# A change to a kernel

A Trainium2 kernel in raw Bass. Each change is traced through the code before it is run; then its result is given, and at the end why.

## The inputs

From the reference program:

~~~python
kernel_name = 'mk_decoder_preln_d1_seqx_r4_9ad3fe'
~~~

The reference program's inputs, by name, type and shape:

~~~text
x: float32 [16, 128, 256]
ctx_1024: float32 [16, 128, 256]
L0_attn_latent_w: float32 [256, 72]
L0_attn_latent_b: float32 [72]
L0_attn_Wd_w: float32 [16, 256, 72]
L0_attn_Wd_b: float32 [16, 72]
L0_attn_out_w: float32 [1152, 256]
L0_attn_out_b: float32 [256]
L0_xattn_w: float32 [1, 1, 256]
L0_xattn_u: float32 [1, 1, 256]
L0_ffn_router_w: float32 [8, 256]
L0_ffn_w_gate: float32 [8, 512, 256]
L0_ffn_w_up: float32 [8, 512, 256]
L0_ffn_w_down: float32 [8, 256, 512]
~~~

## The kernel

This version passes the check below. Parts that the changes do not touch are left out, as marked.

~~~python
import numpy as np
import concourse.bass as bass
from concourse import mybir
from contextlib import ExitStack
B, T, C = 16, 128, 256
H, L = 16, 72
NE, F = 8, 512
GB = 4
NG = B // GB
NU = NG * 16
EPS = 1e-5
TN = B * T
TW = 256
CAP = TN + TW
HW = 128
NT = (2 * TN + NE * (TW - 1)) // TW
NBIG = 2 * TN // TW
NREST = NT - NBIG
PHASES = [-(-(2 * (TN * 3 // 4) - NE * (TW - 1)) // TW), NT]
NX = 4
NQ = L // 8
NB = 2
NK = B // NB
PAIRED = 5
UNITS = ([(k, NB * k + i, hq) for k in range(PAIRED) for hq in range(4) for i in range(NB)]
         + [(k, NB * k + i, hq) for k in range(PAIRED, NK) for i in range(NB) for hq in range(4)])
PER = 4 * NB
PARTS_Q = ((0, 2), (2, 4), (4, 6), (6, 8), (8, 9))
# ... lines 29 to 31 left out
def packed_upto(b):
    return 1 + max(packing(n)[0] for n, u in enumerate(UNITS) if u[1] == b)
# ... lines 34 to 46 left out
    return sum(parts_of(i) for i in range(max(j, 0)))
def unit(j, n=0):
    return 2 * j + n if j < NBIG else 2 * NBIG + j - NBIG
def gathered(j):
# ... lines 51 to 60 stand in the diff
S.6 w8.0.0.1 w8.0.0.2 Y.3 w8.0.0.3 xb.2 xb.3 xb.0 T.4 w1.1.0
S.7 T.5 wa.0.0 Y.4
S.8 N.6 N.7 q.2.0 wb.0.0
S.9 T.6 bn.1.2.0.0 w6.0.1 Y.5 w7.0.1 w8.0.1.0 q.2.1 bn.1.2.0.2
S.10 kt.1 T.7 Y.6 q.2.2 N.8 w2.1.0 w3.1.0 Y.7 T.8 N.9 agg.1.2.0.4 rs.1.2.0.4
S.11 va.1 bn.1.3.0.0 ctx.2 vb.1 bn.1.3.0.2
S.12 Y.8 N.10 N.11 w4.1.0 w5.1.0 T.9 agg.1.3.0.4 xb.1 rs.1.3.0.4 w8.0.1.1 w8.0.1.2 w1.1.1 q.2.3 Y.9 N.12 T.10
S.13 w8.0.1.3 wa.0.1
S.14 O.0.0 T.11 Y.10 q.2.4 N.13 wb.0.1 w6.1.0
S.15 O.0.1 T.12 Y.11 w7.1.0 w8.1.0.0 N.14 N.15 Y.12 w2.1.1 O.0.2 T.13
S.16 nmb.1.2.0.4 w3.1.1 w4.1.1 q.3.0 w5.1.1 Y.13 O.0.3 T.14
S.17 w8.1.0.1 q.3.1 N.16 Y.14 O.1.0 O.1.1 w8.1.0.2 w8.1.0.3 w1.2.0 wa.1.0 T.15
S.18 N.17
S.19 T.16 q.3.2 N.18 Y.15 O.1.2 Y.16 xn.1.2.0.0 xn.1.2.0.2 wb.1.0 w6.1.1 w7.1.1 add.0 T.17 w8.1.1.0 O.1.3 tx.1.2.0.4.0 q.3.3 N.19 w2.2.0 T.18
S.20 Y.17
S.21 w3.2.0 w4.2.0 N.20 ctx.3 N.21 tx.1.2.0.4.1 T.19
S.22 w5.2.0 Y.18 w1.2.1 w8.1.1.1 O.2.0 kt.2 q.3.4 N.22 T.20 Y.19 w8.1.1.2 w8.1.1.3
S.23 va.2 vb.2 O.2.1 T.21 Y.20 wa.1.1
S.24 q.4.0 wb.1.1 Y.21 T.22 O.2.2 xb.4 w6.2.0 N.23
S.25 w7.2.0 w8.2.0.0
S.26 q.4.1 xb.5 N.24 Y.22 w2.2.1 T.23 O.2.3 w3.2.1 O.3.0 O.3.1 O.3.2 O.3.3 w4.2.1 w5.2.1 N.25 N.26 add.1 T.24
S.27 Y.23 bn.2.0.0.0 bn.2.0.0.2 agg.2.0.0.4 rs.2.0.0.4 q.4.2 N.27 Y.24 w1.3.0 T.25 q.4.3 nr.0.0.4 sig.0.0.0 w8.2.0.1
S.28 Y.25 w8.2.0.2 x2.0.0.0.0 T.26 sig.0.0.2 w8.2.0.3 wa.2.0 q.4.4
S.29 O.4.0 N.28 Y.26 T.27 x2.0.0.2.0 N.29 out.0.0.4
S.30 O.4.1 bn.3.0.0.0 bn.3.0.0.2 agg.3.0.0.4 wb.2.0 w6.2.1 Y.27 rs.3.0.0.4 T.28
S.31 O.4.2 O.4.3 T.29 nmb.3.0.0.4 xn.3.0.0.0 w7.2.1 w8.2.1.0 xn.3.0.0.2 xd.0.0.4 Y.28
S.32 N.30 w2.3.0 q.5.0 Y.29 N.31 N.32 tx.3.0.0.4.0 w3.3.0 T.30
S.33 O.5.0 w4.3.0 w5.3.0 w1.3.1 q.5.1 Y.30 O.5.1 w8.2.1.1 tx.3.0.0.4.1 w8.2.1.2 T.31
S.34 w8.2.1.3 lg.0.0.4.0 lg.0.0.4.2 Y.31 T.32 lgc.0.0.4 N.33 N.34
S.35 q.5.2 r1.0.0.4 r2.0.0.4 ra.0.0.4 O.5.2 add.2 nmb.1.3.0.4 O.5.3 N.35 T.33 Y.32 xn.1.3.0.0 xn.1.3.0.2 wa.2.1
S.36 r3.0.0.4 rw.0.0.4 r4.0.0.4.0.0 Y.33 N.36 T.34
S.37 q.5.3 Y.34 tx.1.3.0.4.0 T.35 wb.2.1 w6.3.0 w7.3.0
S.38 w8.3.0.0 q.5.4 N.37 N.38 O.6.0 tx.1.3.0.4.1 r4.0.0.4.0.2 Y.35 T.36 O.6.1 O.6.2 w2.3.1 w3.3.1 w8.3.0.1
S.39 r4.0.0.4.1.0 w8.3.0.2 q.6.0 Y.36 T.37
S.40 w4.3.1 O.6.3 r4.0.0.4.1.2 N.39 xb.6 N.40 xb.7 kt.3 O.7.0 Y.37 T.38
S.41 bn.2.1.0.0
S.42 T.39 q.6.1 Y.38
S.43 Y.39 O.7.1 T.40 w5.3.1 N.41 w8.3.0.3 wa.3.0 N.42 O.7.2 O.7.3 q.6.2 add.3 bn.2.1.0.2 agg.2.1.0.4 rs.2.1.0.4 va.3 Y.40 vb.3 N.43 T.41
S.44 nr.1.0.4 T.42 sig.1.0.0 x2.1.0.0.0 sig.1.0.2 x2.1.0.2.0 q.6.3 Y.41 out.1.0.4 wb.3.0 w6.3.1
S.45 N.44 T.43 O.8.0 O.8.1 bn.3.1.0.0 bn.3.1.0.2
S.46 N.45 Y.42 q.6.4 agg.3.1.0.4 O.8.2 O.8.3 rs.3.1.0.4 Y.43 T.44 nmb.3.1.0.4 xn.3.1.0.0 xn.3.1.0.2
S.47 w7.3.1 N.46 w8.3.1.0 O.9.0 O.9.1 O.9.2 Y.44
S.48 add.4 xd.1.0.4 O.9.3 N.47 T.45 tx.3.1.0.4.0 O.10.0 O.10.1 N.48 T.46 w8.3.1.1 w8.3.1.2 w8.3.1.3 q.7.0 Y.45 tx.3.1.0.4.1
S.49 q.7.1 O.10.2 Y.46 lg.1.0.4.0 T.47 lg.1.0.4.2 lgc.1.0.4 O.10.3 wa.3.1 N.49 r1.1.0.4 Y.47 wb.3.1
S.50 r2.1.0.4 T.48 q.7.2
S.51 ra.1.0.4 r3.1.0.4 rw.1.0.4 r4.1.0.4.0.0 T.49
S.52 Y.48 N.50 q.7.3 Y.49 N.51 r4.1.0.4.0.2 O.11.0 O.11.1 N.52 add.5 O.11.2 O.11.3 T.50 r4.1.0.4.1.0 bn.2.2.0.0
S.53 T.51 Y.50
S.54 bn.2.2.0.2 agg.2.2.0.4 q.7.4 T.52 Y.51
S.55 rs.2.2.0.4 nr.2.0.4 N.53 N.54 Y.52 sig.2.0.0 x2.2.0.0.0 sig.2.0.2 x2.2.0.2.0 T.53
S.56 N.55 O.12.0 O.12.1 bn.3.2.0.0 bn.3.2.0.2 agg.3.2.0.4 T.54
S.57 Y.53 O.12.2 rs.3.2.0.4 nmb.3.2.0.4 O.12.3 xn.3.2.0.0 Y.54 xn.3.2.0.2 N.56 T.55 xd.2.0.4 tx.3.2.0.4.0 Y.55 T.56 tx.3.2.0.4.1
S.58 N.57
S.59 lg.2.0.4.0 out.2.0.4 N.58 lg.2.0.4.2 T.57 lgc.2.0.4 r4.1.0.4.1.2 r1.2.0.4 r2.2.0.4
S.60 O.13.0 O.13.1 N.59 ra.2.0.4 r3.2.0.4 N.60 Y.56 rw.2.0.4 O.13.2 r4.2.0.4.0.0 T.58
# ... lines 116 to 137 left out
def schedule():
    order = [(name, *map(int, a)) for name, *a in (w.split(".") for w in STEPS.split())]
# ... lines 140 to 142 left out
    def split_w(j, k):
        if j < NBIG:
            emit("sw", j, k)
            if j + 2 < NBIG:
                emit("lw", j + 2, k)
            elif j + 3 < NT:
                emit("lw", j + 3, k)
# ... lines 150 to 156 left out
    for j in range(10, NBIG):
# ... lines 158 to 168 left out
        if j == NBIG - 3:
            for k in range(3):
                emit("lw", NBIG, k)
        if j == NBIG - 1:
            for k in range(6):
                emit("lw", NBIG + 3 + k // 3, k % 3)
    for j in range(NBIG, NT):
# ... lines 176 to 182 left out
        if j == NBIG:
            for k in range(6):
                emit("lw", NBIG + 5 + k // 3, k % 3)
    result(NT - 1)
    return order
class Waits:
    def __init__(self, eng):
        self.eng, self.met = eng, {}
    def wait_ge(self, sem, value):
# ... lines 192 to 198 stand in the diff
    ALU = mybir.AluOpType
    ACT = mybir.ActivationFunctionType
    AX = mybir.AxisListType
# ... lines 202 to 206 left out
    def xt_count(*s):
        return sum(z[0] == "tx" and z[1] == s[1] and place[z] <= place[s] for z in place)
# ... lines 209 to 212 left out
    ctx = ExitStack()
    with ctx:
        def sb(name, shape, dt=fp32, stack=ctx):
            return stack.enter_context(nc.sbuf_tensor(name, shape, dt))
        def sem(name):
            return ctx.enter_context(nc.semaphore(name))
        X = sb("X", [128, B, C])
        XN = sb("XN", [128, GB, C])
        EX = sb("EX", [128, GB, C])
        WK = [sb(f"WK{i}", [128, GB, C]) for i in range(2)]
# ... lines 223 to 240 left out
        Wd = sb("Wd", [128, 2, 2, NQ, 128], f32r, s1)
        KT = [sb(f"KT{i}", [L, 512], fp32, s1) for i in range(2)]
        V = [sb(f"V{i}", [128, GB, L], fp32, s1) for i in range(2)]
        qP = sb("qP", [128, NQ, 128 * NB], fp32, s1)
        qT = [sb(f"qT{i}", [L, H, 128 * NB], fp32, s1) for i in range(2)]
        EB = [sb(f"EB{i}", [128, 4, 128], fp32, s1) for i in range(3)]
        PT = [sb(f"PT{i}", [128, 512], fp32, s1) for i in range(2)]
        ZT = [sb(f"ZT{i}", [L, 4, 128 * NB], fp32, s1) for i in range(2)]
        maskr = sb("maskr", [128, 4, 128], f32r, s1)
        identr = sb("identr", [128, 128], f32r, s1)
        zP = [sb(f"zP{i}", [128, NQ, 128 * NB], fp32, s1) for i in range(2)]
        Ow = sb("Ow", [128, NQ, C], fp32, s1)
        Lw = sb("Lw", [128, 2, 2, L], f32r, s1)
        s1.close()
        xnTs = [xnTa, xnTb]
        def ow_head(h):
            return qT[0][:, (h + 4) % H, :]
# ... lines 258 to 267 left out
        Y = [sb(f"Y{i}", [128, 2, C]) for i in range(2)]
# ... lines 269 to 271 left out
        P = [ctx.enter_context(nc.psum_tensor(f"P{i}", [128, 512], fp32)) for i in range(6)]
        PO = ctx.enter_context(nc.psum_tensor("PO", [128, 2, 512], fp32))
        quarters = PO[:, :, :].rearrange("p a (h c) -> p (a h) c", h=2)
        QB, SB, PTB, YB, TR = P[0], [P[1], P[2]], P[3], P[4], P[5]
        GP, UP, TG = [P[0], P[1]], [P[2], P[3]], P[4]
        off = [0]
        def piece(n):
            off[0] += n
            return small[:, off[0] - n:off[0]]
        nm = piece(4)
        mv1 = piece(32).rearrange("p (b s) -> p b s", s=2)
        st = piece(24).rearrange("p (b s) -> p b s", s=6)
        rs1 = piece(16)
        ve = piece(16)
        mv2 = piece(8).rearrange("p (b s) -> p b s", s=2)
        rs2 = piece(4)
        nr = piece(4)
        mr = piece(4)
        NM = [piece(4) for _ in range(3)]
# ... lines 291 to 297 stand in the diff
        rwf = piece(16)
        rt = piece(14 * 32).rearrange("p (n b e) -> p n b e", n=14, e=NE)
        io = piece(32).rearrange("p (b e) -> p b e", e=NE)
        ios = piece(32).rearrange("p (b e) -> p b e", e=NE)
        obb = piece(256)
        RUN = piece(NE)
        ecap = piece(NE)
        jio = piece(NT)
        big = piece(NT * NE).rearrange("p (j e) -> p j e", e=NE)
        big2 = piece(NT * NE).rearrange("p (j e) -> p j e", e=NE)
        pl = piece(16 * NE).rearrange("p (n e) -> p n e", e=NE)
        pj = piece(8 * NT).rearrange("p (n j) -> p n j", j=NT)
        nhalf = piece(4)
        N2 = 2 * NE
        NB2 = NBIG - PHASES[0]
        bigr = [piece(NT * N2).rearrange("p (j e) -> p j e", e=N2) for _ in range(2)]
        pr = piece(7 * N2).rearrange("p (n e) -> p n e", e=N2)
        rem, twos = piece(NE), piece(NE)
        scal = piece(2)
        pos, half = piece(NT), piece(NT)
# ... lines 318 to 324 stand in the diff
        pad = EX[:, 3, 0:144].rearrange("p (a c) -> p a c", c=2)
        xv = x.rearrange("b t c -> t b c")
        ov = out.rearrange("b t c -> t b c")
# ... lines 328 to 342 left out
        s_cpool, s_cact, s_cdve = sem("pool_constants"), sem("act_constants"), sem("dve_constants")
        s_nhalf, s_zero, s_d0, s_padset, s_rowset = sem("power_set"), sem("arena_zeroed"), sem("d0_filled"), sem("padding_set"), sem("zero_row_set")
        s_vown, s_gown = sem("dve_own"), sem("pool_own")
        s_bn, s_ve, s_rstd, s_nmb, s_xn = sem("bn_done"), sem("var_ready"), sem("rstd_ready"), sem("shift_ready"), sem("xn_ready")
        s_tx, s_txhi, s_txlo, s_xt3 = sem("xn_transposed"), sem("xt_hi"), sem("xt_lo"), sem("xt3_ready")
# ... lines 348 to 354 stand in the diff
        s_Y, s_z = sem("mixed"), sem("zt_ready")
        s_zd = [sem(f"z_packed{i}") for i in range(2)]
        s_zh = [[sem(f"z_packed_half{i}{j}") for j in range(2)] for i in range(2)]
        s_owh = sem("ow_by_head_loaded")
# ... lines 359 to 375 left out
        s_dn, s_y, s_acc = sem("down"), sem("y_ready"), sem("y_added")
        s_ws = [[sem(f"rest_w_loaded{i}_{k}") for k in range(3)] for i in range(NREST)]
        s_gts = sem("rest_rows_copied")
# ... lines 379 to 386 stand in the diff
        tr2_free, last2 = {}, None
        xn_free, last_xn = {}, None
        sig_before = {}
        x2_count = {"p": 0, "d": 0}
        x2_at = {}
        for at, s in enumerate(ORDER):
# ... lines 393 to 395 left out
            if name in ("tx", "kt", "r3") or name == "va" or (name == "lg" and a[3] == 0):
                tr_free[s] = last
            if name == "tx" and xt_bank(a[0], a[1], a[4]) is TR:
                last = (s_txlo if a[0] == 1 else s_xt3, xt_count(*s))
            elif name == "kt":
                last = (s_kth, nth(*s))
            elif name == "vb":
# ... lines 403 to 413 left out
            elif name == "nmb":
                xn_free[a[0], a[1], a[2]] = last_xn
                last_xn = a
            elif name == "nr":
                sig_before[s] = before("sig", at)
# ... lines 419 to 427 stand in the diff
            sp = Waits(e)
            x_load = lambda g: e.dma_start(X[:, GB * g:GB * g + GB, :], xv[:, GB * g:GB * g + GB, :]).then_inc(s_x[g], 16)
            x_load(0)
            e.dma_start(rLw, lw).then_inc(s_lw, 16)
            e.dma_start(rWd, wd).then_inc(s_wd, 16)
            sp.wait_ge(s_wd, 16)
            x_load(1)
            def load_ctx(g):
                if g:
                    sp.wait_ge(s_evv, nth("w1", g - 1, 1))
                e.dma_start(CX, ctxin[:, :, GB * g:GB * (g + 1), :]).then_inc(s_ctx, 16)
                if g == 0:
                    e.dma_start(Ow[:, :, :], ow).then_inc(s_ow, 16)
                    sp.wait_ge(s_padset, 2)
                    for k in range(2):
                        e.dma_start(xs.rearrange("(a p r) c -> a p (r c)", a=2, p=128)[k], EX[:, 3, 0:144]).then_inc(s_fill, 16)
                    sp.wait_ge(s_rowset, 1)
                    e.dma_start(xd[TN:TN + 1, :], WK[0][0:1, 0, :]).then_inc(s_fill, 16)
                    x_load(2)
                    x_load(3)
            def queries_by_head(k, i):
                sp.wait_ge(s_qp, q_tiles(k, i))
# ... lines 450 to 456 stand in the diff
                if b < B - 1 and (nb == 1 or b % NB == NB - 1):
                    sp.wait_ge(s_z, n + 1)
                    sp.wait_ge(s_O, 4 * NB * (k - 1))
                    buf, half, _ = z_home(n)
# ... lines 461 to 473 stand in the diff
                lo, hi = GB * g + b0, GB * g + b0 + nb
                e.dma_start(ov[:, lo:hi, :], X[:, lo:hi, :]).then_inc(s_out[g + b0 // 2], 16)
            def store_xn(g, b0, nb):
                sp.wait_ge(s_xn, 2 * nth("xn", 3, g, b0, nb - 2))
                r0 = T * (GB * g + b0)
                e.dma_start(xd[r0:r0 + T * nb, :].rearrange("(b t) c -> t b c", t=T), XN[:, b0:b0 + nb, :]).then_inc(s_xd[g + b0 // 2], 16)
            def load_rest_w(j, k):
# ... lines 481 to 491 left out
                e.dma_start(WL[r][:, a:b], wf[bass.ds(v, 1), :, a:b].rearrange("a p n -> (a p) n")).then_inc(s_ws[r][k], 16)
            def load_w(j, k):
# ... lines 494 to 498 left out
                else:
                    sp.wait_ge(s_wb, total["wb"])
                    sp.wait_ge(s_scan, 4 * total["w5"])
# ... lines 502 to 506 left out
                e.dma_start(WR[i][:, a:b], wf[bass.ds(v, 1), :, a:b].rearrange("a p n -> (a p) n")).then_inc(s_wf[i][k], 16)
            def load_tk(j):
# ... lines 509 to 515 left out
                if j < NBIG:
                    e.dma_start(TK[:, j, :, :], xs[bass.ds(v, TW), :].rearrange("(p a) c -> p a c", a=2)).then_inc(s_tk[j % 4], 16)
                else:
                    e.dma_start(TK[:, j, 0, :], xs[bass.ds(v, HW), :]).then_inc(s_tk[j % 4], 16)
            for name, *a in ORDER:
                if name == "ctx":
# ... lines 522 to 526 left out
                elif name == "owh":
# ... lines 528 to 530 left out
                elif name == "xd":
                    store_xn(*a)
                elif name == "lw" and a[0] >= NBIG:
                    load_rest_w(*a)
                elif name == "lw":
# ... lines 536 to 544 left out
        def tensor_program(e):
            pe = Waits(e)
            def mm3(o, lt, rt_, start, stop, skip=False):
                for n, (a, b) in enumerate(((0, 0), (0, 1), (1, 0))):
                    r = e.matmul(o, lt(a), rt_(b), start=start and n == 0, stop=stop and n == 2, skip_group_check=skip)
                return r
# ... lines 551 to 556 left out
            def transpose_xn(kind, g, b0, nb, k):
                pe.wait_ge(s_xn, 2 * nth("xn", kind, g, b0, nb - 2))
                pe.wait_ge(s_cpool, POOLC["ident"])
                bank = xt_bank(kind, g, k)
                if bank is TR:
                    tr_wait("tx", kind, g, b0, nb, k)
                for b in range(b0, b0 + nb):
                    p = e.transpose(bank[:, 128 * b:128 * b + 128], XN[:, b, 128 * k:128 * k + 128], ident[:, :])
                p.then_inc(s_tx, 1)
            def keys(g):
                xnT = xnTs[g % 2]
                pe.wait_ge(s_txlo, xt_count("tx", 1, g, 0, GB, 1))
                pe.wait_ge(s_cact, ACTC["lw"])
                pe.wait_ge(s_cdve, DVEC["lw"])
                tr_wait("kt", g)
                for k in range(2):
                    p = mm3(TR[0:L, :], lambda a: Lw[:, a, k, :], lambda a: xnT[:, a, k, :], k == 0, k == 1)
                p.then_inc(s_kt, 1)
            def values(g):
                pe.wait_ge(s_kth, nth("kt", g))
                tr_wait("va", g)
# ... lines 578 to 601 stand in the diff
                    o = 256 * (m - PARTS_Q[i][0])
                    for k_ in range(2):
                        p = mm3(QB[:, o:o + 256], lambda a: Wd[:, a, k_, m, :], lambda a: xnT[:, a, k_, c:c + 256], k_ == 0, k_ == 1)
                p.then_inc(s_q, 1)
            def scores(n):
                k, b, hq = UNITS[n]
                g, S = b // GB, SB[n % 2]
                c, r = 128 * (b % NB), 128 * (b % GB)
# ... lines 610 to 619 stand in the diff
                                 start=False, stop=True, skip_group_check=True)
                p.then_inc(s_S, 1)
            def transpose_probs(n):
# ... lines 623 to 627 left out
            def mix(n):
                _, b, hq = UNITS[n]
                g = b // GB
# ... lines 631 to 637 stand in the diff
                buf, half, _ = z_home(n)
                o = PO[:, 1, 256:512]
                if i == 0:
                    pe.wait_ge(s_owh, 32)
# ... lines 642 to 644 left out
                for j in range(4):
                    p = e.matmul(o, ZT[buf][:, j, 128 * half:128 * half + 128], ow_head(4 * i + j), start=4 * i + j == 0, stop=4 * i + j == H - 1)
                p.then_inc(s_O, 1)
            def project(b, i):
                o = PO[:, 0, 256 * (b % 2):256 * (b % 2) + 256]
                if i == 0:
# ... lines 651 to 653 left out
                    for j in range(2):
                        pe.wait_ge(s_zd[j], 64 * ((min(z, ZTWO) + 1 - j) // 2))
                    for j in range(4):
                        if z > ZTWO + j:
                            pe.wait_ge(s_zh[j // 2][j % 2], 64 * ((z - ZTWO + 3 - j) // 4))
                for m in range(*PARTS_O[i]):
                    p = e.matmul(o, zP[b // NB % 2][:, m, 128 * (b % NB):128 * (b % NB) + 128], Ow[:, m, :], start=m == 0, stop=m == NQ - 1)
# ... lines 661 to 667 left out
            def logits(g, b0, nb, q):
                if q == 0:
                    pe.wait_ge(s_xt3, xt_count("tx", 3, g, 0, GB, 1) if g < NG - 1 else xt_count("tx", 3, g, 2, 2, 1))
                    tr_wait("lg", g, b0, nb, q)
                for b in (b0 + q, b0 + q + 1):
                    for k in range(2):
                        p = e.matmul(TR[:, NE * b:NE * b + NE], XT3[:, k, 128 * b:128 * b + 128], rwf[:, NE * k:NE * k + NE], start=k == 0, stop=k == 1)
                p.then_inc(s_lg, 1)
            def ranks(g, b0, nb):
                pe.wait_ge(s_r2, nth("r2", g, b0, nb))
                pe.wait_ge(s_cact, ACTC["onem"])
# ... lines 679 to 699 left out
            def gate_up(j, n):
# ... lines 701 to 710 left out
                for bank, m, k0 in ((GP[n], gate, 0), (UP[n], up, 1)):
                    pe.wait_ge(s_wlo[k0], j + 1)
                    for q in range(2):
                        fc = 2 * n + q
                        for k in range(2):
                            p = mm3(bank[:, TW * q:TW * q + TW], lambda a: m[:, a, k, 128 * fc:128 * fc + 128], lambda a: x_[:, a, k, :], k == 0, k == 1)
                    p.then_inc(s_up, 1)
            def rest_gate_up(j):
# ... lines 719 to 724 left out
                for bank, m, k0 in ((GP[u % 2], gate, 0), (UP[u % 2], up, 1)):
                    pe.wait_ge(s_ws[j - NBIG][k0], 16)
                    for fc in range(4):
                        for k in range(2):
                            p = e.matmul(bank[:, HW * fc:HW * fc + HW], m[:, k, 128 * fc:128 * fc + 128], x_[:, k, :], start=k == 0, stop=k == 1)
                    p.then_inc(s_up, 1)
            def rest_down(j):
# ... lines 732 to 735 left out
                for fc in range(4):
                    p = e.matmul(PO[:, j % 2, 0:C], HS[j % 2][:, fc, :], dn[:, fc, :], start=fc == 0, stop=fc == 3)
                p.then_inc(s_dn, 1)
            def down(j):
# ... lines 740 to 746 left out
                for a_ in range(2):
                    for fc in range(4):
                        p = mm3(O[:, C * a_:C * a_ + C], lambda a: HR[j % 2][:, a, fc, 128 * a_:128 * a_ + 128], lambda a: dn[:, a, fc, :], fc == 0, fc == 3)
                p.then_inc(s_dn, 1)
            for name, *a in ORDER:
                if name == "tx":
                    transpose_xn(*a)
                elif name == "kt":
# ... lines 755 to 762 stand in the diff
                    scores(*a)
                elif name == "T":
                    transpose_probs(*a)
# ... lines 766 to 784 left out
                    rest_down(*a)
                elif name == "dn":
                    down(*a)
# ... lines 788 to 794 stand in the diff
            e.activation(Lw[:, 0], rLw, ACT.Copy).then_inc(s_cact, 1)
            ac.wait_ge(s_cpool, POOLC["ident"])
            e.activation(identr[:, :], ident[:, :], ACT.Copy).then_inc(s_cact, 1)
            ac.wait_ge(s_cpool, POOLC["mask"])
            e.activation(maskr[:, :, :], mf, ACT.Copy).then_inc(s_cact, 1)
            ac.wait_ge(s_cpool, POOLC["ut"])
            e.activation(Utr[:, :], ut_f, ACT.Copy).then_inc(s_cact, 1)
            ac.wait_ge(s_cpool, POOLC["ones"])
            e.activation(onem[:, :], XN[:, 0, 0:128], ACT.Copy).then_inc(s_cact, 1)
            ac.wait_ge(s_wd, 16)
            e.activation(Wd[:, 0], rWd, ACT.Copy, scale=0.25).then_inc(s_cact, 1)
            def constants():
                ac.wait_ge(s_small, N_SMALL)
                e.activation(ew, xws, ACT.Exp).then_inc(s_cact, 1)
                e.activation(xus, xus, ACT.Exp).then_inc(s_cact, 1)
            def normalise(kind, g, b0, q):
                nb = 4 if kind == 1 or g < NG - 1 else 2
                mvy = (rs1[:, GB * g:GB * g + GB] if kind == 1 else rs2)
                ac.wait_ge(s_nmb, nth("nmb", kind, g, b0, nb))
                prior = xn_free[kind, g, b0]
                if prior:
                    ac.wait_ge(s_tx, nth("tx", *prior, 1))
                    if prior[0] == 3:
                        ac.wait_ge(s_xd[prior[1] + prior[2] // 2], 16)
                else:
                    ac.wait_ge(s_cact, ACTC["onem"])
                for b in (q, q + 1):
                    e.activation(XN[:, b0 + b, :], X[:, GB * g + b0 + b, :], ACT.Identity, bias=nm[:, b:b + 1], scale=mvy[:, b:b + 1]).then_inc(s_xn, 1)
            def xt_hi(kind, g, b0, nb, k):
                c = slice(128 * b0, 128 * (b0 + nb))
                ac.wait_ge(s_tx, nth("tx", kind, g, b0, nb, k))
                if kind == 1:
                    if g >= 2:
                        ac.wait_ge(s_q, q_upto(g - 2))
                    e.activation(xnTs[g % 2][:, 0, k, c], xt_bank(kind, g, k)[:, c], ACT.Copy).then_inc(s_txhi, 1)
                else:
                    ac.wait_ge(s_lg, before("lg", ORDER.index(("tx", kind, g, b0, nb, k))))
                    e.activation(XT3[:, k, c], TR[:, c], ACT.Copy).then_inc(s_xt3, 1)
            def copy_keys(g):
                ac.wait_ge(s_kt, nth("kt", g))
# ... lines 835 to 849 stand in the diff
                    e.activation(qP[:, m, :], QB[:, o:o + 256], ACT.Identity, bias=wdb_s[:, m:m + 1]).then_inc(s_qp, 1)
            def exps(n):
                S, i = SB[n % 2], n % 3
                ac.wait_ge(s_max, n + 1)
                ac.wait_ge(s_T, n - 2)
                for j in range(4):
                    e.activation(EB[i][:, j, :], S[:, 128 * j:128 * j + 128], ACT.Exp, bias=NM[i][:, j:j + 1], accum_out=SM[i][:, j:j + 1]).then_inc(s_exp, 1)
# ... lines 857 to 860 left out
            def ctx_exp(g, k):
                n = nth("w1", g, k)
# ... lines 863 to 867 left out
            def ctx_cur(g, k):
                n = nth("w2", g, k)
                ac.wait_ge(s_wexp, n)
                ac.wait_ge(s_wb, n - 2)
                ac.wait_ge(s_cact, ACTC["eu"])
                e.activation(cuv[k], epv, ACT.Copy, scale=xus[:, k:k + 1]).then_inc(s_wcu, 1)
            def ctx_cur_v(g, k):
                n = nth("w4", g, k)
                ac.wait_ge(s_evv, n)
                ac.wait_ge(s_wb, n - 2)
                e.activation(cwv[k], evv, ACT.Copy, scale=xus[:, k:k + 1]).then_inc(s_wcw, 1)
# ... lines 879 to 884 left out
            def gate(g, b0, b):
# ... lines 886 to 888 left out
                ac.wait_ge(s_cact, ACTC["ut"])
                if (g - 1, b) in x2_at:
                    ac.wait_ge(*x2_at[g - 1, b])
                for b_ in (b, b + 1):
                    e.activation(EX[:, b_, :], X[:, GB * g + b_, :], ACT.Tanh, bias=mr[:, b_ - b0:b_ - b0 + 1], scale=nr[:, b_ - b0:b_ - b0 + 1]).then_inc(s_sig, 1)
# ... lines 894 to 913 left out
            def rows_hi(j):
                ac.wait_ge(s_tg, j + 1)
                ac.wait_ge(s_up, 2 * unit(j - 1))
                if j >= NBIG:
                    e.activation(GS[j % 2][:, :, :], TG[:, 0:C].rearrange("p (k t) -> p k t", k=2), ACT.Copy).then_inc(s_gts, 1)
# ... lines 919 to 931 left out
            def weigh(j):
# ... lines 933 to 936 left out
                for a_ in range(parts_of(j)):
                    e.activation(Y[j % 2][:, a_, :], PO[:, j % 2, C * a_:C * a_ + C], ACT.Copy, scale=TK[:, j, a_, 1:2]).then_inc(s_y, 1)
            for name, *a in ORDER:
                if name == "consts":
                    constants()
                elif name == "xn":
                    normalise(*a)
                elif name == "tx":
# ... lines 945 to 952 stand in the diff
                    exps(*a)
                elif name == "T":
                    copy_probs(*a)
                elif name == "w1":
                    ctx_exp(*a)
                elif name == "w2":
                    ctx_cur(*a)
                elif name == "w4":
# ... lines 961 to 977 left out
        def vector_program(e):
# ... lines 979 to 988 left out
            def split_weights():
                ve_.wait_ge(s_cact, ACTC["lw"])
                sub_lo(Lw[:, 1], rLw, Lw[:, 0]).then_inc(s_cdve, 1)
                ve_.wait_ge(s_cact, ACTC["wd"])
                flat = lambda a: a.rearrange("p k m r -> p (k m r)")
                e.scalar_tensor_tensor(out=flat(Wd[:, 1]), in0=flat(rWd), scalar=0.25, in1=flat(Wd[:, 0].bitcast(fp32)),
                                       op0=ALU.mult, op1=ALU.subtract).then_inc(s_cdve, 1)
# ... lines 996 to 1002 stand in the diff
                e.tensor_copy(ecap, pl[:, 0, :].bitcast(i32)).then_inc(s_cdve, 1)
                e.tensor_copy(jio, pj[:, 0, :].bitcast(i32)).then_inc(s_cdve, 1)
                e.tensor_copy(q4[:, 2:4, :], q4[:, 0:2, :].bitcast(i32)).then_inc(s_cdve, 1)
                e.tensor_copy(RUN, pl[:, 0, :].bitcast(i32)).then_inc(s_cdve, 1)
            def bn(kind, g, b0, q):
# ... lines 1008 to 1015 left out
            def aggregate(kind, g, b0, nb):
                mv = mv1[:, GB * g:GB * g + GB, :] if kind == 1 else mv2
                n = nth("agg", kind, g, b0, nb)
                ve_.wait_ge(s_bn, 2 * nth("bn", kind, g, b0, nb - 2))
                if kind > 1:
                    ve_.wait_ge(s_xn, 2 * before("xn", ORDER.index(("agg", kind, g, b0, nb))))
# ... lines 1022 to 1026 left out
            def shift(kind, g, b0, nb):
                mv, y = (mv1[:, GB * g:GB * g + GB, :], rs1[:, GB * g:GB * g + GB]) if kind == 1 else (mv2, rs2)
                ve_.wait_ge(s_rstd, nth("agg", kind, g, b0, nb))
                ve_.wait_ge(s_xn, 2 * before("xn", ORDER.index(("nmb", kind, g, b0, nb))))
                e.scalar_tensor_tensor(out=nm[:, 0:nb], in0=mv[:, 0:nb, 0], scalar=-1.0, in1=y[:, 0:nb], op0=ALU.mult, op1=ALU.mult).then_inc(s_nmb, 1)
            def xt_lo(kind, g, b0, nb, k):
                if kind == 1:
                    c = slice(128 * b0, 128 * (b0 + nb))
                    dst = xnTs[g % 2]
                    ve_.wait_ge(s_txhi, xt_count("tx", kind, g, b0, nb, k))
                    sub_lo(dst[:, 1, k, c], xt_bank(kind, g, k)[:, c], dst[:, 0, k, c]).then_inc(s_txlo, 1)
            def copy_values(g):
                ve_.wait_ge(s_va, nth("va", g))
# ... lines 1040 to 1051 stand in the diff
                e.tensor_reduce(NM[n % 3], SB[n % 2][:, :].rearrange("p (h s) -> p h s", h=4), AX.X, ALU.max, negate=True).then_inc(s_max, 1)
            def row_rcp(n):
                ve_.wait_ge(s_exp, 4 * (n + 1))
                e.reciprocal(SM[n % 3], SM[n % 3]).then_inc(s_rcp, 1)
            def copy_mixed(n):
                buf, half, uses = z_home(n)
                c = 128 * (UNITS[n][1] % NB if half is None else half)
                ve_.wait_ge(s_Y, n + 1)
                if half is None:
                    ve_.wait_ge(s_zd[buf], 64 * uses)
                else:
                    ve_.wait_ge(s_zd[buf], 64 * (ZTWO // 2))
                    ve_.wait_ge(s_zh[buf][half], 64 * uses)
                e.tensor_copy(ZT[buf][:, :, c:c + 128], YB[0:L, :].rearrange("p (h t) -> p h t", h=4)).then_inc(s_z, 1)
# ... lines 1066 to 1071 left out
            def ctx_kv(g, k):
                n = nth("w1", g, k)
# ... lines 1074 to 1076 left out
                e.tensor_tensor(evv, CX[:, k], epv, ALU.mult).then_inc(s_evv, 1)
            def scan(g, k, i, n):
# ... lines 1079 to 1084 left out
                if i % 2:
                    r = e.tensor_tensor_scan(dst[:, ::-1], D0[:, k, ::-1], src[:, ::-1], 0.0, ALU.mult, ALU.add)
                else:
                    r = e.tensor_tensor_scan(dst, D0[:, k, :], src, 0.0, ALU.mult, ALU.add)
                r.then_inc(s_scan, 1)
            def wkv_rcp(g, k, b):
                ve_.wait_ge(s_wsum, 5 * (nth("w6", g, k) - 1) + 2)
                e.reciprocal(cuv[k][:, b, :], cuv[k][:, b, :]).then_inc(s_wrcp, 1)
            def half_rstd(g, b0, nb):
                ve_.wait_ge(s_rstd, nth("agg", 2, g, b0, nb))
                ve_.wait_ge(s_sig, 2 * sig_before["nr", g, b0, nb])
                e.tensor_scalar(nr, rs2, 0.5, None, ALU.mult).then_inc(s_nr, 1)
                e.scalar_tensor_tensor(out=mr[:, 0:nb], in0=mv2[:, 0:nb, 0], scalar=-0.5, in1=rs2[:, 0:nb], op0=ALU.mult, op1=ALU.mult).then_inc(s_nr, 1)
            def gated(g, b0, b, quick):
# ... lines 1099 to 1101 left out
                e.scalar_tensor_tensor(out=EX[:, b:b + 2, :], in0=EX[:, b:b + 2, :], scalar=1.0, in1=WK[g % 2][:, b:b + 2, :],
                                       op0=ALU.add, op1=ALU.mult).then_inc(s_ex, 1)
# ... lines 1104 to 1128 left out
            def choose_first(g, b0, nb):
# ... lines 1130 to 1132 left out
                ve_.wait_ge(s_cdve, DVEC["run"])
# ... lines 1134 to 1150 left out
            def slots(g, b0, nb):
                OH, S2, E2, FD, KE, PR, M, I, Z, SF, ab = views(nb)
                key, n = PR[:, 1], nth("r3", g, b0, nb)
                run = RUN.unsqueeze(1).broadcast_to([128, nb, NE])
# ... lines 1155 to 1162 left out
            def weights(g, b0, nb):
                OH, S2, E2, FD, KE, PR, M, I, Z, SF, ab = views(nb)
                ve_.wait_ge(s_rexp, nth("rw", g, b0, nb))
# ... lines 1166 to 1169 left out
            eid, rs, un, tmp = (pj[0:1, n, 0:PHASES[0]] for n in range(1, 5))
# ... lines 1171 to 1191 left out
            def plan_rows():
# ... lines 1193 to 1201 left out
                e.tensor_copy(PI[0:1, NT:NT + n], rs).then_inc(s_pr, 1)
# ... lines 1203 to 1243 left out
            def last_rows():
# ... lines 1245 to 1249 left out
                mark(e.scalar_tensor_tensor(out=by_kind(bases), in0=by_kind(bases), scalar=float(TW), in1=ecap[0:1, :].unsqueeze(1).broadcast_to([1, 2, NE]),
                                            op0=ALU.mult, op1=ALU.add))
                done(e.tensor_tensor(cmp, jio[0:1, 0:N2].unsqueeze(1).broadcast_to([1, n2, N2]), ent.unsqueeze(2).broadcast_to([1, n2, N2]), ALU.is_equal))
                done(e.tensor_tensor(sel, cmp, bases.unsqueeze(1).broadcast_to([1, n2, N2]), ALU.mult))
                done(e.tensor_reduce(rows, sel, AX.X, ALU.add))
                done(e.scalar_tensor_tensor(out=rows, in0=at, scalar=float(TW), in1=rows, op0=ALU.mult, op1=ALU.add))
                done(e.scalar_tensor_tensor(out=rows, in0=at_half, scalar=float(HW), in1=rows, op0=ALU.mult, op1=ALU.add))
                done(e.tensor_scalar(move, rows, -1.0, RUN[0:1, NE - 1:NE], ALU.mult, ALU.add))
                done(e.tensor_tensor(move, move, unused, ALU.mult))
# ... lines 1259 to 1272 left out
            def rest_hidden(j):
# ... lines 1274 to 1277 left out
                e.tensor_tensor(HS[j % 2][:, :, :].rearrange("p f t -> p (f t)"), SG[u % 2][:, :], UP[u % 2][:, :], ALU.mult).then_inc(s_h, 1)
            def hidden(j, n):
# ... lines 1280 to 1283 left out
                e.tensor_tensor(HF[n][:, :], SG[n][:, :], UP[n][:, :], ALU.mult).then_inc(s_h, 1)
# ... lines 1285 to 1288 left out
            for s in ORDER:
                name, a = s[0], s[1:]
                if name == "split":
                    split_weights()
                elif name == "consts":
                    constants()
                elif name == "bn":
                    bn(*a)
                elif name == "agg":
                    aggregate(*a)
                elif name == "nmb":
                    shift(*a)
                elif name == "tx":
# ... lines 1302 to 1309 stand in the diff
                    row_rcp(*a)
                elif name == "Y":
                    copy_mixed(*a)
                elif name == "add":
                    add_x1(*a)
                elif name == "w1":
                    ctx_kv(*a)
                elif name in ("w2", "w3", "w4", "w5"):
# ... lines 1318 to 1334 left out
                elif name == "rw":
# ... lines 1336 to 1358 left out
        def gpsimd_program(e):
# ... lines 1360 to 1387 left out
            def zero_arena():
                po.wait_ge(s_cact, ACTC["wd"])
                po.wait_ge(s_cdve, DVEC["wd"])
                e.memset(arena[:, :], 0.0).then_inc(s_zero, 1)
                po.wait_ge(s_zero, 1)
                po.wait_ge(s_cact, ACTC["ew"])
# ... lines 1394 to 1398 left out
            def rstd(kind, g, b0, nb):
                y = rs1[:, GB * g:GB * g + GB] if kind == 1 else rs2
                po.wait_ge(s_nhalf, 1)
                po.wait_ge(s_ve, nth("agg", kind, g, b0, nb))
                e.tensor_tensor(y[:, 0:nb], ve[:, 0:nb], nhalf[:, 0:nb], ALU.pow).then_inc(s_rstd, 1)
            def probs(n):
                i = n % 3
                po.wait_ge(s_rcp, n + 1)
                e.tensor_tensor(EB[i][:, :, :], EB[i][:, :, :], SM[i].unsqueeze(2).broadcast_to([128, 4, 128]), ALU.mult).then_inc(s_prob, 1)
            def add_bias(i):
                xb = X[:, 2 * i:2 * i + 2, :]
                po.wait_ge(s_xn, 2 * nth("xn", 1, i // 2, 0, 2))
                po.wait_ge(s_small, N_SMALL)
                e.tensor_tensor(xb, xb, obb.unsqueeze(1).broadcast_to([128, 2, C]), ALU.add).then_inc(s_xb, 1)
# ... lines 1413 to 1426 left out
            def wkv(g, k, n):
                po.wait_ge(s_wrcp, 4 * n)
                po.wait_ge(s_wsum, 5 * (n - 1) + 4)
                e.tensor_tensor(cwv[k], cwv[k], cuv[k], ALU.mult).then_inc(s_wsum, 1)
# ... lines 1431 to 1435 left out
            def scatter_slots(g, b0, nb, c, q):
# ... lines 1437 to 1441 left out
                for b in (b0 + q, b0 + q + 1):
                    e.indirect_dma_start(xs, bass.IndirectOffsetOnAxis(ap=SL[:, g, c, b:b + 1], axis=0),
                                         TKS[:, g, c, b, :], None).then_inc(s_sc[g], 16)
            def gather_rows(j):
# ... lines 1446 to 1454 left out
                for a_ in range(parts_of(j)):
                    e.indirect_dma_start(XG[i][:, a_, :], None, xd[0:(TN * 3 // 4, TN + 1)[phase(j)], :],
                                         bass.IndirectOffsetOnAxis(ap=TK[:, j, a_, 0:1].bitcast(i32), axis=0)).then_inc(s_xg[i], 16)
            def load_first_w(j, k):
# ... lines 1459 to 1461 left out
                po.wait_ge(s_scan, 4 * total["w5"])
                po.wait_ge(s_wsum, 5 * total["wa"])
                v = e.value_load(PI[0:1, j:j + 1], min_val=0, max_val=NE - 1)
                e.dma_start(WR[0][:, a:b], wf[bass.ds(v, 1), :, a:b].rearrange("a p n -> (a p) n")).then_inc(s_gw[k], 16)
            def load_first_tk(j):
# ... lines 1467 to 1471 left out
                e.dma_start(TK[:, j, :, :], xs[bass.ds(v, TW), :].rearrange("(p a) c -> p a c", a=2)).then_inc(s_gtk[j], 16)
# ... lines 1473 to 1478 left out
                for a_ in range(parts_of(j)):
                    e.indirect_dma_start(outr, bass.IndirectOffsetOnAxis(ap=TK[:, j, a_, 0:1].bitcast(i32), axis=0), Y[j % 2][:, a_, :], None,
                                         bounds_check=TN - 1, oob_is_err=False, compute_op=ALU.add).then_inc(s_acc, 16)
# ... lines 1482 to 1488 stand in the diff
                    rstd(*a)
                elif name == "N":
                    probs(*a)
                elif name == "xb":
                    add_bias(*a)
                elif name == "w6":
                    add_den(*a, nth(*s))
                elif name == "w7":
# ... lines 1497 to 1513 left out
        block = ctx.enter_context(nc.Block())
# ... lines 1515 to 1529 left out
def _lay(inputs):
    g = {k: np.asarray(v) for k, v in inputs.items()}
    wg = g["L0_ffn_w_gate"].transpose(0, 2, 1).reshape(NE, 2, 128, F).transpose(0, 2, 1, 3).reshape(NE, 128, 2 * F)
    wu = g["L0_ffn_w_up"].transpose(0, 2, 1).reshape(NE, 2, 128, F).transpose(0, 2, 1, 3).reshape(NE, 128, 2 * F)
    wn = g["L0_ffn_w_down"].transpose(0, 2, 1).reshape(NE, 4, 128, C).transpose(0, 2, 1, 3).reshape(NE, 128, 4 * C)
    a = {
# ... lines 1536 to 1545 stand in the diff
        "rw": g["L0_ffn_router_w"].T.reshape(2, 128, NE).transpose(1, 0, 2).reshape(128, 2 * NE),
        "wf": np.concatenate([wg, wu, wn], axis=2),
    }
    return {k: np.ascontiguousarray(v) for k, v in a.items()}
def kernel(**inputs):
    import concourse.bacc as bacc
    from concourse.bass_utils import run_bass_kernel_spmd as run
# ... lines 1553 to 1555 left out
    out = nc.dram_tensor("out", (B, T, C), mybir.dt.float32, kind="ExternalOutput").ap()
    xs = nc.dram_tensor("xs", (NE * CAP, 2), mybir.dt.float32, kind="Internal").ap()
    xd = nc.dram_tensor("xd", (TN + 1, C), mybir.dt.float32, kind="Internal").ap()
    build(nc, **args, out=out, xs=xs, xd=xd)
    r = run(nc, [arrays], core_ids=[0])
    return r.results[0]["out"]
~~~

## The check

Each version is built for the chip and then run in the instruction-level simulator with its race detector on. The run must end, and the outputs must be finite and agree with the reference within bounds. A version can fail by a data race, a semaphore race, a deadlock, NaN or inf, wrong values, a read of memory that it has not written, or a refusal by the build. The simulator fills memory that was never written with NaN and refuses most reads of bytes that still belong to an earlier tile. The race detector takes semaphore waits and drains, with what follows from them, as order. Queue order serves between TensorE's matmuls and transposes, except in the row-tile case below; on another engine it does not order a compute instruction's write after an earlier compute instruction's read, whatever the distance. It also counts as data races, when nothing orders them, two engines on one PSUM bank and 32-partition quadrant, reads included; two matmuls from different row tiles of one tiling mode into one bank and quadrant; and two Pool instructions in which different Q7 cores both read or both write the same 16 partitions, the cores being counted from each operand's start partition. A wait on an engine's compute instruction covers its earlier compute instructions. Most reads of SBUF or PSUM bytes last written under another tensor's name are refused, padding included.

## Change 1, to the kernel above

~~~diff
--- before.py
+++ after.py
@@ -51,10 +51,10 @@
     return sum(parts_of(i) for i in range(j % NX, j + 1, NX))
 STEPS = """
 bn.1.0.0.0 ctx.0 ctx.1 bn.1.0.0.2 agg.1.0.0.4 rs.1.0.0.4 nmb.1.0.0.4 xn.1.0.0.0 split xn.1.0.0.2 tx.1.0.0.4.0 tx.1.0.0.4.1 consts kt.0 bn.1.1.0.0
-    bn.1.1.0.2 qd.0 w1.0.0 agg.1.1.0.4
-S.0 qd.1
-S.1 va.0 rs.1.1.0.4 nmb.1.1.0.4 vb.0 w2.0.0 N.0 qd.2 xn.1.1.0.0 N.1 xn.1.1.0.2 w3.0.0 w6.0.0
-S.2 qd.3 T.0 w4.0.0 w5.0.0 tx.1.1.0.4.0 w1.0.1 N.2 q.1.0
+    bn.1.1.0.2 q.0.0 q.0.1 q.0.2 q.0.3 q.0.4 va.0 vb.0 w1.0.0 agg.1.1.0.4
+S.0
+S.1 rs.1.1.0.4 nmb.1.1.0.4 w2.0.0 N.0 xn.1.1.0.0 N.1 xn.1.1.0.2 w3.0.0 w6.0.0
+S.2 T.0 w4.0.0 w5.0.0 tx.1.1.0.4.0 w1.0.1 N.2 q.1.0
 S.3 w7.0.0 q.1.1 Y.0 tx.1.1.0.4.1 T.1
 S.4 q.1.2 w8.0.0.0 w2.0.1 q.1.3 Y.1 N.3 T.2 w3.0.1 w4.0.1
 S.5 q.1.4 w5.0.1 N.4 Y.2 N.5 T.3
@@ -192,7 +192,7 @@
         if value > self.met.get(id(sem), 0):
             self.met[id(sem)] = value
             self.eng.wait_ge(sem, value)
-def build(nc, x, ctxin, lw, lb, wd, wdbt, wdb, ow, ob, xw, xu, rw, wf, out, xs, xd):
+def build(nc, x, ctxin, lw, lb, wd, wdb, ow, owh, ob, xw, xu, rw, wf, out, xs, xd):
     fp32 = mybir.dt.float32
     f32r = mybir.dt.float32r
     i32 = mybir.dt.int32
@@ -291,7 +291,6 @@
         SM = [piece(4) for _ in range(3)]
         lbc = piece(1)
         wdb_s = piece(NQ)
-        wdbh = piece(H)
         xws = piece(2)
         xus = piece(2)
         ew = piece(2)
@@ -318,7 +317,6 @@
         q4 = piece(4 * (NREST + 1)).rearrange("p (n i) -> p n i", i=NREST + 1)
         assert off[0] <= 2640
         rWd = arena[:, 0:2304].rearrange("p (k m r) -> p k m r", k=2, m=NQ)
-        WdH = Wd[:, :, :, :, :].rearrange("p a k m (i h) -> p a k h (m i)", h=H)
         rLw = arena[:, 2304:2304 + 2 * L].rearrange("p (k l) -> p k l", k=2)
         mf = EX[:, 0:2, :].rearrange("p a (b s) -> p (a b) s", s=128)
         ut_f = EX[:, 2, 0:128]
@@ -348,7 +346,6 @@
         s_kt, s_kth = sem("keys"), sem("keys_ready")
         s_va, s_v = sem("values"), sem("values_ready")
         s_q, s_qp = sem("queries"), sem("queries_biased")
-        s_q0, s_qt = sem("first_queries"), sem("first_queries_ready")
         s_qd = [sem(f"queries_by_head{i}") for i in range(2)]
         s_S, s_max, s_exp, s_rcp, s_prob = sem("scores"), sem("row_max"), sem("exps"), sem("row_rcp"), sem("probs")
         s_T, s_pt = sem("probs_transposed"), sem("pt_ready")
@@ -379,8 +376,8 @@
         POOLC = {n: i + 1 for i, n in enumerate(("ident", "mask", "iota", "ut", "ones"))}
         IDX = len(POOLC) + NG + 4
         ACTC = {n: i + 1 for i, n in enumerate(("lw", "identr", "mask", "ut", "onem", "wd", "ew", "eu"))}
-        DVEC = {n: i + 1 for i, n in enumerate(("lw", "wd", "wdb", "wdbh", "ios", "ecap", "jio", "halves", "run"))}
-        N_SMALL = 7 * 16
+        DVEC = {n: i + 1 for i, n in enumerate(("lw", "wd", "wdb", "ios", "ecap", "jio", "halves", "run"))}
+        N_SMALL = 6 * 16
         def xt_bank(kind, g, k):
             return PTB if (kind, g, k) == (1, 0, 1) else TR
         tr_free, last = {}, None
@@ -419,9 +416,9 @@
         def tk_loaded(j):
             return (s_gtk[j], 16) if j < 3 else (s_tk[j % 4], 16 * (j // 4 + (j % 4 == 3)))
         def q_tiles(k, i):
-            return NQ * (k - 1) + PARTS_Q[i][1]
+            return NQ * k + PARTS_Q[i][1]
         def q_loaded(k):
-            return 16 * NQ * ((k + 1) // 2)
+            return 16 * NQ * (k // 2 + 1)
         def q_upto(g):
             return max(nth(*s) for s in ORDER if s[0] == "q" and s[1] // 2 == g)
         def sync_program(e):
@@ -450,7 +447,7 @@
                 if k > 1:
                     sp.wait_ge(s_S, PER * (k - 1))
                 for m in range(*PARTS_Q[i]):
-                    e.dma_start(qT[k % 2][8 * m:8 * m + 8, :, :], qP[:, m, :]).then_inc(s_qd[k % 2], 16)
+                    e.dma_start(qT[k % 2][m:m + L - NQ + 1:NQ, :, :], qP[:, m, :]).then_inc(s_qd[k % 2], 16)
             def pack_z(n):
                 k, b, hq = UNITS[n]
                 z, nb = packing(n)
@@ -461,13 +458,12 @@
                     c = slice(0, 128 * NB) if nb == NB else slice(128 * (b % NB), 128 * (b % NB) + 128)
                     c_in = c if half is None else slice(128 * half, 128 * half + 128)
                     for j in range(4):
-                        o = 8 * (4 * hq + j)
-                        e.dma_start(zP[k % 2][o:o + 8, :, c], ZT[buf][:, j, c_in]).then_inc(s_zd[buf] if half is None else s_zh[buf][half], 16)
+                        o = 32 * hq + j
+                        e.dma_start(zP[k % 2][o:o + 29:4, :, c], ZT[buf][:, j, c_in]).then_inc(s_zd[buf] if half is None else s_zh[buf][half], 16)
             def load_ow_by_head():
                 sp.wait_ge(s_S, PER * (NK - 1))
-                by_head = ow.rearrange("p m c -> (p m) c").rearrange("(h l) c -> l h c", l=L)
-                e.dma_start(qT[0][:, 4:16, :], by_head[:, 0:12, :]).then_inc(s_owh, 16)
-                e.dma_start(qT[0][:, 0:4, :], by_head[:, 12:16, :]).then_inc(s_owh, 16)
+                e.dma_start(qT[0][:, 4:16, :], owh[:, 0:12, :]).then_inc(s_owh, 16)
+                e.dma_start(qT[0][:, 0:4, :], owh[:, 12:16, :]).then_inc(s_owh, 16)
             def store_x2(g, b0, nb):
                 for b in range(b0, b0 + nb, 2):
                     sp.wait_ge(*x2_at[g, b])
@@ -578,24 +574,13 @@
                 for b in range(GB):
                     p = e.transpose(TR[:, L * b:L * b + L], KT[g % 2][:, 128 * b:128 * b + 128], ident[0:L, 0:L])
                 p.then_inc(s_va, 1)
-            def first_queries(hq):
-                pe.wait_ge(s_cact, ACTC["wd"])
-                pe.wait_ge(s_cdve, DVEC["wd"])
-                pe.wait_ge(s_txlo, 2)
-                pe.wait_ge(s_qt, 4 * hq)
-                for bank, j0 in ((QB, 0), (YB, 2)):
-                    for j in range(2):
-                        h = 4 * hq + j0 + j
-                        for k_ in range(2):
-                            p = mm3(bank[0:L, 256 * j:256 * j + 256], lambda a: WdH[:, a, k_, h, :], lambda a: xnTs[0][:, a, k_, 0:256],
-                                    k_ == 0, k_ == 1)
-                    p.then_inc(s_q0, 1)
             def queries(k, i):
                 g = k // 2
                 xnT = xnTs[g % 2]
-                pe.wait_ge(s_qt, H)
+                pe.wait_ge(s_cact, ACTC["wd"])
+                pe.wait_ge(s_cdve, DVEC["wd"])
                 pe.wait_ge(s_txlo, xt_count("tx", 1, g, 0, GB, 1))
-                if i or k > 1:
+                if i or k:
                     pe.wait_ge(s_qp, q_tiles(k, i - 1) if i else q_tiles(k - 1, len(PARTS_Q) - 1))
                 c = 256 * (k % 2)
                 for m in range(*PARTS_Q[i]):
@@ -610,10 +595,7 @@
                 pe.wait_ge(s_cact, ACTC["mask"])
                 pe.wait_ge(s_exp, 4 * (n - 1))
                 e.matmul(S[:, :], identr[:, :], maskr[:, :, :].rearrange("p a b -> p (a b)"), start=True, stop=False, skip_group_check=True)
-                if k:
-                    pe.wait_ge(s_qd[k % 2], q_loaded(k))
-                else:
-                    pe.wait_ge(s_qt, 4 * (hq + 1))
+                pe.wait_ge(s_qd[k % 2], q_loaded(k))
                 pe.wait_ge(s_kth, nth("kt", g))
                 for j in range(4):
                     p = e.matmul(S[:, 128 * j:128 * j + 128], qT[k % 2][:, 4 * hq + j, c:c + 128], KT[g % 2][:, r:r + 128],
@@ -631,7 +613,6 @@
                 pe.wait_ge(s_pt, n + 1)
                 pe.wait_ge(s_v, nth("vb", g))
                 pe.wait_ge(s_z, n)
-                pe.wait_ge(s_qt, H)
                 e.matmul(YB[0:L, :], V[g % 2][:, b % GB, :], PT[n % 2][:, :], start=True, stop=True).then_inc(s_Y, 1)
             def project_by_head(b, i):
                 n = 4 * b + i
@@ -755,8 +736,6 @@
                     keys(*a)
                 elif name == "va":
                     values(*a)
-                elif name == "qd":
-                    first_queries(*a)
                 elif name == "q":
                     queries(*a)
                 elif name == "S":
@@ -788,7 +767,7 @@
         def scalar_program(e):
             ac = Waits(e)
             for dst, src in ((lbc[0:L, :], lb.rearrange("(l a) -> l a", a=1)),
-                             (wdb_s, wdb), (wdbh[0:L, :], wdbt), (xws, xw), (xus, xu), (rwf, rw),
+                             (wdb_s, wdb), (xws, xw), (xus, xu), (rwf, rw),
                              (obb, ob.rearrange("(a c) -> a c", a=1).broadcast_to([128, C]))):
                 e.dma_start(dst, src).then_inc(s_small, 16)
             ac.wait_ge(s_lw, 16)
@@ -835,15 +814,10 @@
                 if g >= 2:
                     ac.wait_ge(s_S, last_of(g - 2))
                 e.activation(KT[g % 2][:, :], TR[0:L, :], ACT.Identity, bias=lbc[0:L, :]).then_inc(s_kth, 1)
-            def first_queries(hq):
-                ac.wait_ge(s_q0, 2 * hq + 1)
-                ac.wait_ge(s_cdve, DVEC["wdbh"])
-                for j in range(2):
-                    h = 4 * hq + j
-                    e.activation(qT[0][:, h, :], QB[0:L, 256 * j:256 * j + 256], ACT.Identity, bias=wdbh[0:L, h:h + 1]).then_inc(s_qt, 1)
             def copy_queries(k, i):
                 ac.wait_ge(s_q, nth("q", k, i))
-                if k > 1:
+                ac.wait_ge(s_cdve, DVEC["wdb"])
+                if k:
                     ac.wait_ge(s_qd[(k - 1) % 2], q_loaded(k - 1))
                 for m in range(*PARTS_Q[i]):
                     o = 256 * (m - PARTS_Q[i][0])
@@ -945,8 +919,6 @@
                     xt_hi(*a)
                 elif name == "kt":
                     copy_keys(*a)
-                elif name == "qd":
-                    first_queries(*a)
                 elif name == "q":
                     copy_queries(*a)
                 elif name == "S":
@@ -996,7 +968,6 @@
             def constants():
                 ve_.wait_ge(s_small, N_SMALL)
                 e.tensor_scalar(wdb_s, wdb_s, 0.25, None, ALU.mult).then_inc(s_cdve, 1)
-                e.tensor_scalar(wdbh[0:L, :], wdbh[0:L, :], 0.25, None, ALU.mult).then_inc(s_cdve, 1)
                 ve_.wait_ge(s_cpool, POOLC["iota"])
                 e.tensor_copy(ios, io.bitcast(i32)).then_inc(s_cdve, 1)
                 ve_.wait_ge(s_cpool, IDX)
@@ -1040,12 +1011,6 @@
                 if g >= 2:
                     ve_.wait_ge(s_Y, last_of(g - 2))
                 e.tensor_copy(V[g % 2][:, :, :], TR[:, 0:GB * L].rearrange("p (b l) -> p b l", b=GB)).then_inc(s_v, 1)
-            def first_queries(hq):
-                ve_.wait_ge(s_q0, 2 * hq + 2)
-                ve_.wait_ge(s_cdve, DVEC["wdbh"])
-                for j in range(2):
-                    h = 4 * hq + 2 + j
-                    e.tensor_scalar(qT[0][:, h, :], YB[0:L, 256 * j:256 * j + 256], wdbh[0:L, h:h + 1], None, ALU.add).then_inc(s_qt, 1)
             def row_max(n):
                 ve_.wait_ge(s_S, n + 1)
                 ve_.wait_ge(s_exp, 4 * (n - 1))
@@ -1302,8 +1267,6 @@
                     xt_lo(*a)
                 elif name == "vb":
                     copy_values(*a)
-                elif name == "qd":
-                    first_queries(*a)
                 elif name == "S":
                     row_max(*a)
                 elif name == "N":
@@ -1482,7 +1445,7 @@
             zeroed = False
             for s in ORDER:
                 name, a = s[0], s[1:]
-                if name == "qd" and not zeroed:
+                if name == "q" and not zeroed:
                     zero_arena()
                     zeroed = True
                 if name == "rs":
@@ -1536,10 +1499,10 @@
         "x": g["x"], "ctxin": g["ctx_1024"].transpose(2, 0, 1).reshape(2, 128, B, T).transpose(1, 0, 2, 3),
         "lw": g["L0_attn_latent_w"].reshape(2, 128, L).transpose(1, 0, 2),
         "lb": g["L0_attn_latent_b"],
-        "wd": g["L0_attn_Wd_w"].reshape(H, 2, 128, NQ, 8).transpose(2, 1, 3, 4, 0).reshape(128, 2, NQ, 128),
-        "wdbt": g["L0_attn_Wd_b"].T,
-        "wdb": g["L0_attn_Wd_b"].reshape(H, NQ, 8).transpose(2, 0, 1).reshape(128, NQ),
-        "ow": g["L0_attn_out_w"].reshape(128, NQ, C),
+        "wd": g["L0_attn_Wd_w"].reshape(H, 2, 128, 8, NQ).transpose(2, 1, 4, 3, 0).reshape(128, 2, NQ, 128),
+        "wdb": g["L0_attn_Wd_b"].reshape(H, 8, NQ).transpose(1, 0, 2).reshape(128, NQ),
+        "ow": g["L0_attn_out_w"].reshape(4, 4, 8, NQ, C).transpose(0, 2, 1, 3, 4).reshape(128, NQ, C),
+        "owh": g["L0_attn_out_w"].reshape(H, L, C).transpose(1, 0, 2),
         "ob": g["L0_attn_out_b"],
         "xw": g["L0_xattn_w"].reshape(2, 128).T,
         "xu": g["L0_xattn_u"].reshape(2, 128).T,
~~~

### Trace

1. Hunks in order.
 - STEPS: `qd.0` to `qd.3` go; `q.0.0` to `q.0.4`, `va.0`, `vb.0` enter before `S.0`. `ctx.0 ctx.1` stay on the first line.
 - `build` signature: `wdbt` out, `owh` in.
 - Piece `wdbh`, view `WdH`, semaphores `s_q0` and `s_qt` out.
 - `DVEC` loses `wdbh`; `N_SMALL` goes from 7·16 to 6·16.
 - `q_tiles` and `q_loaded` count k = 0 too.
 - `queries_by_head`: strided rows of `qT`. `pack_z`: strided rows of `zP`. `load_ow_by_head`: reads `owh`.
 - PE: `first_queries` out; `queries`, `scores` and `mix` change their waits.
 - ACT: one small load fewer, `first_queries` out, `copy_queries` waits on `wdb`.
 - DVE: the `wdbh` scaling and `first_queries` out.
 - Pool: `zero_arena` is triggered by the first `q`.
 - `_lay`: new orders for `wd`, `wdb`, `ow`; new `owh`.

2. The latent permutation. `wd` becomes `reshape(H, 2, 128, 8, NQ).transpose(2, 1, 4, 3, 0)`, so column r of tile m is 16i + h with l = 9i + m. `wdb` is `reshape(H, 8, NQ).transpose(1, 0, 2)`, so partition 16i + h, column m: the same l. The DMA writes `qT[k % 2][m:m + L - NQ + 1:NQ]`, which is m:m+64:9. For m = 0 this gives rows 0, 9, ..., 63; for m = 4, 4 to 67; for m = 8, 8 to 71. That is eight rows each, all inside 72, and row 9i + m receives l = 9i + m. The order i, h, t matches the source. The step lies in dim 0, where the Trainium skill's DMA page says partitions are taken from. Does this scramble q? No.

3. `zP`. Destination `o:o + 29:4` with `o = 32 * hq + j` gives 32hq + 4a + j for a = 0..7. The largest end is 96 + 3 + 29 = 128, and the last row is 127. Source row l = 9a + m lands in partition 32hq + 4a + j, column m. `ow` as `reshape(4, 4, 8, NQ, C).transpose(0, 2, 1, 3, 4)` has rows (hq, a, j), the same partition. The contraction in `project` agrees.

4. `owh` is `reshape(H, L, C).transpose(1, 0, 2)`, so [l, h, c], equal to the removed `by_head` view. Heads 0..11 go to slots 4..15 and 12..15 to 0..3, matching `(h + 4) % H`. The dictionary keys match the new signature.

5. Counts. `q_tiles(0, 4)` = 9, and `q_tiles(1, 0)` = 9 + 2 = 11. Each tile gives one `s_qp` increment, so the values hold. `q_loaded(0)` = 144 on `s_qd[0]`, `q_loaded(1)` = 144 on `s_qd[1]`, `q_loaded(2)` = 288, and `q_loaded(7)` = 576 on `s_qd[1]` after k = 1, 3, 5, 7. Nine DMAs of 16 per k supply them exactly. Small loads: lb, wdb, xw, xu, rw, ob make six, which is `N_SMALL`. The DVE constants are incremented as wdb 3, ios 4, ecap 5, jio 6, halves 7, run 8, matching the shortened tuple.

6. Bank hand-over. `queries(0, 0)` writes QB with no predecessor there in the order; later parts wait `s_qp`. In `mix`, `s_qt` guarded YB against the DVE bias copies of the first queries, which are gone; `s_z` still covers YB's reuse. `values(0)` retains `tr_wait` and `s_kth`. `wdb_s` is written by the DVE scaling, and ACT now waits `s_cdve` for it before the first read. No conflict appears here.

7. The removed route for q(0) ran PE, then ACT and DVE straight into `qT[0]`, with no DMA. The new one passes through the sync queue. Does SP reach q(0) in time? `scores(0)` now has `pe.wait_ge(s_qd[k % 2], q_loaded(k))` ahead of its four score matmuls, value 144 on `s_qd[0]`. The only printed increments are in `queries_by_head`, in `sync_program`. That program walks ORDER with `if name == "ctx":` first; the dispatch bodies are left out, but `load_ctx` and `queries_by_head` are both defined on this queue.

8. SP by hand. After the initial loads, `ctx.0` issues the CX load for group 0, then `Ow`, padding and X loads. Next in ORDER is `ctx.1`, before any `q.0.*`. In `load_ctx(1)`: `if g: sp.wait_ge(s_evv, nth("w1", g - 1, 1))`, thus `nth("w1", 0, 1)`. The list has `w1.0.0` before `S.0` and `w1.0.1` in the `S.2` line, so the value is 2. SP stops until the second `s_evv`.

9. Who raises it? `ctx_kv` on DVE: `e.tensor_tensor(evv, CX[:, k], epv, ALU.mult).then_inc(s_evv, 1)`. DVE loops `for s in ORDER`; `w1.0.0` gives 1. Before `w1.0.1` it meets `S.0`, `S.1` and `S.2`, each a `row_max`. `row_max(0)` does `ve_.wait_ge(s_S, n + 1)`, value 1.

10. `s_S` becomes 1 from `scores(0)` on PE, which waits `s_qd[0] >= 144`. That needs q(0) DMAs issued by SP, which stands at `ctx.1`. The cycle: SP waits DVE's `w1.0.1`; DVE waits PE's `S.0`; PE waits SP's `q.0.0` to `q.0.4`.

11. Could something break it? In the earlier version `scores(0)` waited `s_qt`, raised by ACT and DVE, so SP parked at `ctx.1` harmlessly until `w1.0.1`; its first `q` was `q.1.0`, after `w1.0.1` in the same line. Now `q.0.*` stands behind `ctx.1`. The wait is unconditional for g = 1, and `Waits` drops a wait only when that queue has already met the value, but SP has no earlier `s_evv` wait. `load_ctx` cannot skip it by timing either, since DVE is at most at 1. Lines 140 to 142 of `schedule` are left out, but the printed token order is otherwise taken in sequence.

12. Remaining place: `zero_arena` at the first `q` on Pool waits `wd` on ACT and DVE and `ew` on ACT, all raised without SP passing `ctx.1`. It neither helps nor hurts the cycle.

13. Weighing: the permutation, counts and bank order are consistent. The three-queue cycle of steps 8 to 10 occurs on every schedule and before any score exists, so no output comparison would be reached. The forecast is a hang at the first score, with the small remaining doubt resting on the omitted dispatch and `schedule` lines.

Verdict before the run: it deadlocks (chance of passing: 8 in 100).

### Result

The version deadlocked.

~~~text
DeadlockException: Deadlock detected!
simulate(): machine quiescent with 57 timeline(s) still parked — deadlock:
  core 0 I-1943: parked on SemWait { wait: SyncWait { sync_type: semaphore, id: 135, ant_name: Some("queries_by_head0"), wait_mode: sem_ge_imm, wait_value: Some(144), wait_reg: None }, receive_overhead_ns: 29 }
  core 0 I-5348: parked on SemWait { wait: SyncWait { sync_type: semaphore, id: 137, ant_name: Some("scores"), wait_mode: sem_ge_imm, wait_value: Some(1), wait_reg: None }, receive_overhead_ns: 7 }
[cut]
~~~

## Trying a fix

Step 10 found this cycle. `queries_by_head0` at 144 is the wait in `scores(0)`; `scores` at 1 is that in `row_max(0)`. The message is cut before any `s_evv` wait at 2. Moving `ctx.1` behind `w1.0.1` lets SP issue `q.0` first; the wait guarding `CX` stays.

~~~diff
--- before.py
+++ after.py
@@ -51,9 +51,9 @@
     return sum(parts_of(i) for i in range(j % NX, j + 1, NX))
 STEPS = """
-bn.1.0.0.0 ctx.0 ctx.1 bn.1.0.0.2 agg.1.0.0.4 rs.1.0.0.4 nmb.1.0.0.4 xn.1.0.0.0 split xn.1.0.0.2 tx.1.0.0.4.0 tx.1.0.0.4.1 consts kt.0 bn.1.1.0.0
+bn.1.0.0.0 ctx.0 bn.1.0.0.2 agg.1.0.0.4 rs.1.0.0.4 nmb.1.0.0.4 xn.1.0.0.0 split xn.1.0.0.2 tx.1.0.0.4.0 tx.1.0.0.4.1 consts kt.0 bn.1.1.0.0
     bn.1.1.0.2 q.0.0 q.0.1 q.0.2 q.0.3 q.0.4 va.0 vb.0 w1.0.0 agg.1.1.0.4
 S.0
 S.1 rs.1.1.0.4 nmb.1.1.0.4 w2.0.0 N.0 xn.1.1.0.0 N.1 xn.1.1.0.2 w3.0.0 w6.0.0
-S.2 T.0 w4.0.0 w5.0.0 tx.1.1.0.4.0 w1.0.1 N.2 q.1.0
+S.2 T.0 w4.0.0 w5.0.0 tx.1.1.0.4.0 w1.0.1 ctx.1 N.2 q.1.0
 S.3 w7.0.0 q.1.1 Y.0 tx.1.1.0.4.1 T.1
 S.4 q.1.2 w8.0.0.0 w2.0.1 q.1.3 Y.1 N.3 T.2 w3.0.1 w4.0.1
~~~

SP now issues all nine loads of `q.0` before it waits for `s_evv` at 2, so `s_qd[0]` reaches 144 and the first scores can run. The other queues keep their order. `ctx.1` still precedes `w1.1.0`, and no count or space changes. The remaining risk is a race or wrong value in the new query route that the deadlock hid, or a dependence in the omitted lines; the printed waits and permutations agree. Chance of passing: 86 in 100.

The patched version passed the check.

The run confirms that moving `ctx.1` behind `w1.0.1` ends the deadlock and that the rerouted q(0) gives values within bounds in the simulator; the patched version was not run on a chip. It cures the fault: the `s_evv` wait stays, the query route of the change is kept in full, and no wait is added. By the printed order, a place after `q.0.4` on the second line would also do.

## Why change 1 failed

The rule comes from the code: an in-order queue held at a wait cannot issue what the producer of that wait needs. Before the change, `scores(0)` depended on `s_qt`, which ACT and DVE raised, so nothing ahead of `w1.0.1` needed the sync queue to pass `ctx.1`. A chip would hang too (not run); the Trainium skill's page on debugging hangs lists unsatisfiable semaphore waits as a cause.

The trace in hindsight. Steps 7 to 11 decided it, and they hold.

Recounted and agreeing: nine tiles of 16 give 144, `q_loaded(7)` = 576, `N_SMALL` = 6·16, and the last `zP` row is 127.

Steps 7 and 11 rested on the left-out sync dispatch and part of `schedule`; the message and the pass of the patched version bear out the order they assumed. The permutation of steps 2 to 4 is kept by the patched version, which settles its values in the simulator. No second fault showed.

To carry over. When a value is rerouted so that an in-order queue must issue the work that delivers it, walk that queue in program order and check that no earlier wait on it depends, directly or through other engines, on the rerouted value.
